# A change to a kernel

A Trainium2 kernel in raw Bass. Each change is traced through the code before it is run; then its result is given, and at the end why.

## The inputs

From the reference program:

~~~python
kernel_name = 'mk_xattn_ffn_d4_seqx_r4_e07c26'
~~~

The reference program's inputs, by name, type and shape:

~~~text
x: float32 [2, 1024, 256]
ctx_1024: float32 [2, 77, 256]
mask_BxSxS2_bk1: bool [2, 1024, 77]
mask_BxS2_bk0: bool [2, 77]
L0_xattn_Wq: float32 [16, 16, 64]
L0_xattn_bq: float32 [16, 64]
L0_xattn_Wk: float32 [16, 16, 64]
L0_xattn_bk: float32 [16, 64]
L0_xattn_Wv: float32 [16, 16, 64]
L0_xattn_bv: float32 [16, 64]
L0_xattn_Wo: float32 [256, 1024]
L0_xattn_bo: float32 [256]
L0_ffn_router_w: float32 [64, 256]
L0_ffn_w_gate: float32 [64, 256, 192]
L0_ffn_w_up: float32 [64, 256, 192]
L0_ffn_w_down: float32 [64, 192, 256]
L0_ffn_ws_gate_up: float32 [256, 384]
L0_ffn_ws_down: float32 [192, 256]
L1_xattn_Wq: float32 [256, 256]
L1_xattn_bq: float32 [256]
L1_xattn_Wk: float32 [256, 256]
L1_xattn_bk: float32 [256]
L1_xattn_Wv: float32 [256, 256]
L1_xattn_bv: float32 [256]
L1_xattn_Wo: float32 [256, 256]
L1_xattn_bo: float32 [256]
L1_ffn_wqkv: float32 [2, 256, 1536]
L1_ffn_q_scale: float32 [2, 64]
L1_ffn_k_scale: float32 [2, 64]
L1_ffn_wo: float32 [2, 512, 256]
L1_ffn_ln_g: float32 [2, 256]
L1_ffn_ln_b: float32 [2, 256]
L1_ffn_w1: float32 [2, 256, 1364]
L1_ffn_b1: float32 [2, 1364]
L1_ffn_w2: float32 [2, 682, 256]
L1_ffn_b2: float32 [2, 256]
L2_xattn_Wq: float32 [256, 256]
L2_xattn_bq: float32 [256]
L2_xattn_Wk: float32 [256, 256]
L2_xattn_bk: float32 [256]
L2_xattn_Wv: float32 [256, 256]
L2_xattn_bv: float32 [256]
L2_xattn_Wo: float32 [256, 256]
L2_xattn_bo: float32 [256]
L2_ffn_Wg: float32 [256, 8]
L2_ffn_W1: float32 [8, 256, 1024]
L2_ffn_b1: float32 [8, 1024]
L2_ffn_W2: float32 [8, 1024, 256]
L2_ffn_b2: float32 [8, 256]
L3_xattn_Wq: float32 [256, 1024]
L3_xattn_Wkv: float32 [256, 2048]
L3_xattn_Wo: float32 [1024, 256]
L3_xattn_bo: float32 [256]
L3_ffn_Wg: float32 [256, 8]
L3_ffn_bg: float32 [8]
L3_ffn_W1: float32 [8, 256, 1024]
L3_ffn_b1: float32 [8, 1024]
L3_ffn_W2: float32 [8, 1024, 256]
L3_ffn_b2: float32 [8, 256]
~~~

## The kernel

This version passes the check below. Parts that the changes do not touch are left out, as marked.

~~~python
from contextlib import ExitStack
import numpy as np
import concourse.bass as bass
from concourse import mybir
F32 = mybir.dt.float32
BF16 = mybir.dt.bfloat16
U8 = mybir.dt.uint8
U32 = mybir.dt.uint32
I32 = mybir.dt.int32
ALU = mybir.AluOpType
ACT = mybir.ActivationFunctionType
AX = mybir.AxisListType.X
P = 128
B, S, D = 2, 1024, 256
T = B * S // P
TB = S // P
J = 77
DC = D // P
# ... lines 19 to 22 left out
        self.sem, self.names, self.n = sem, names, len(names)
    def at(self, t, name):
        return (t + 2) * self.n + self.names.index(name) + 1
# ... lines 26 to 31 left out
def reuse(eng, sems, t, u, per=1):
# ... lines 33 to 55 left out
    def sb(self, name, shape, dt=F32):
        return self.ctx.enter_context(self.nc.sbuf_tensor(f"{self.name}_{name}", shape, dt))
    def pair(self, name, shape, dt=F32):
        return [self.sb(f"{name}{u}", shape, dt) for u in range(2)]
    def bank(self, name, width=512):
        return self.ctx.enter_context(self.nc.psum_tensor(f"{self.name}_{name}_bank", [P, width], F32))
    def sem(self, name):
        handle = self.k.stage_sems.enter_context(self.nc.semaphore(f"{self.name}_{name}"))
        self.k.stage_sem_numbers.append(handle.num)
        return handle
    def lasting_sems(self, name, n=2):
        return [self.k.ctx.enter_context(self.nc.semaphore(f"{self.name}_{name}{u}")) for u in range(n)]
    def sems(self, name, n=2):
        return [self.sem(f"{name}{u}") for u in range(n)]
    def steps(self, name, *names):
        return Steps(self.sem(name), *(names or (name,)))
# ... lines 72 to 139 left out
        j.row, j.rest, j.rest2 = (s.sb(a.name + x, [rows, cols]) for x in ("row", "rest", "rest2"))
# ... lines 141 to 145 left out
    a_ps, v_ps = [s.bank(f"a{i}") for i in range(3)], [s.bank(f"v{i}") for i in range(3)]
    projected, kv_done, bias_scaled = s.sem("projected"), s.sem("kvdone"), s.sem("bscaled")
    folded, row_copied, vw_made, vw_copied = s.sem("folded"), s.sem("rowcopied"), s.sem("vwmade"), s.sem("vwcopied")
    stored = s.sems("stored")
    bo_in, row_in, split, parts_out = s.sem("boin"), s.sem("rowin"), s.sem("split"), s.sem("partsout")
# ... lines 151 to 267 left out
        for xbuf, zeroed, n, tile in k.slot_buffers.values():
# ... lines 269 to 279 left out
            self.bias = s.sb("bias", [P, m.e])
# ... lines 281 to 285 left out
            self.w1 = s.sb("w1", [P, m.e, DC, m.hidden])
            self.b1, self.b2 = s.sb("b1", [P, m.e * hc]), s.sb("b2", [P, m.e, D])
# ... lines 288 to 313 left out
def load_x(nc, k, block, after=None):
# ... lines 315 to 319 left out
def attention(nc, k, a, d):
    first = a.name not in k.folded
    ahead = None
    if a.name in k.experts_after:
        ahead = k.ahead = Ahead(k, *k.experts_after[a.name])
    with ExitStack() as ctx:
# ... lines 326 to 335 left out
        before, k.uncombined = k.uncombined, None
# ... lines 337 to 342 left out
        nch, ngr = len(a.chunks), len(a.groups)
# ... lines 344 to 347 left out
        src = k.folded[a.name]
# ... lines 349 to 364 left out
        normed = s.steps("normed")
        turned = s.steps("turned")
        copied = s.steps("copied")
# ... lines 368 to 375 left out
        added = s.steps("added", "x", "stats")
# ... lines 377 to 379 left out
            dve_waited = s.sem("dvewaited")
# ... lines 381 to 383 left out
        if before:
            K = before.m.top
# ... lines 386 to 415 left out
                    def load(t, u):
                        sp.wait_ge(masking.sem, masking.at(t - 2, masking.names[-1]))
                        sp.dma_start(drop[u][:, :], d["mask"][bass.ts(t, P), :]).then_inc(mask_in[u], 16)
# ... lines 419 to 455 left out
                def norm(t, u):
                    if before:
                        dve.wait_ge(combined.sem, combined.at(t, "mean"))
                        dve.wait_ge(scaled_before.sem, scaled_before.at(t, "scaledbefore"))
                    dve.wait_ge(turned.sem, turned.at(t - 2, "turned"))
                    nc.vector.tensor_scalar(xn[u][:, :], row(k.x, t), col(k.mean, t), col(k.rstd, t),
                                            ALU.subtract, ALU.mult).then_inc(normed.sem, 1)
# ... lines 463 to 493 left out
                def add(t, u):
                    dve.wait_ge(mixed.sem, mixed.at(t, "mixed"))
                    nc.vector.tensor_tensor(row(k.x, t), row(k.x, t), out_ps[:, 0:D], ALU.add).then_inc(added.sem, 1)
                    dve.wait_ge(added.sem, added.at(t, "x"))
                    nc.vector.bn_stats(row(k.stats, t), row(k.x, t)).then_inc(added.sem, 1)
# ... lines 499 to 501 left out
                    dve.wait_ge(added.sem, added.at(t, "stats"))
# ... lines 503 to 543 left out
                    def power(t, u):
                        pool.wait_ge(renormed.sem, renormed.at(t, "eps"))
                        nc.gpsimd.tensor_tensor(col(k.rstd, t), col(k.var, t), k.minus_half[:, 0:1], ALU.pow).then_inc(powered.sem, 1)
# ... lines 547 to 555 left out
                        pool.wait_ge(combined.sem, combined.at(t, "eps"))
# ... lines 557 to 568 left out
                    act.wait_ge(turned.sem, turned.at(t, "turned"))
# ... lines 570 to 610 left out
                def turn(t, u):
                    pe.wait_ge(normed.sem, normed.at(t, "normed"))
                    pe.wait_ge(copied.sem, copied.at(t - 1, "copied"))
                    if ahead and (not isinstance(t, int) or t >= 6):
                        pe.wait_ge(recopied.sem, recopied.at(t - 6, "recopied"))
                    for c in range(DC):
                        last = nc.tensor.transpose(turned_ps[:, c * P:(c + 1) * P], xn[u][:, c * P:(c + 1) * P], k.ident[:, :])
                    last.then_inc(turned.sem, 1)
                def return_x(t, u):
                    pe.wait_ge(renormed.sem, renormed.at(t, "xm"))
                    pe.wait_ge(copied.sem, last_but(copied, t, 5, "copied"))
# ... lines 622 to 635 left out
                    pe.wait_ge(copied.sem, copied.at(t, "copied"))
# ... lines 637 to 688 left out
        self.name, self.e, self.top, self.hidden, self.cap, self.tile = name, e, top, hidden, cap, tile
# ... lines 690 to 697 left out
def route(nc, k, m, d, r):
    shared = m is M0
    E, K, G = m.e, m.top, m.group
    groups = T // G
    F = m.hidden
    HC, HP = 2, F // 2
    N = G * P
# ... lines 705 to 713 left out
        y_ps, pos_ps = [s.bank("y0"), s.bank("y1")], s.bank("pos")
# ... lines 715 to 717 left out
            gate, h_t = s.sb("gate", [HP, HC, N]), s.pair("ht", [HP, HC, N])
# ... lines 719 to 727 left out
        gu_made, gated, hidden, y_made, added = (s.steps(n) for n in ("gumade", "gated", "hidden", "ymade", "added"))
# ... lines 729 to 836 left out
                def hide(c, u):
                    dve.wait_ge(gated.sem, gated.at(c, "gated"))
                    dve.wait_ge(y_made.sem, y_made.at(c - 2, "ymade"))
                    nc.vector.tensor_tensor(h_t[u][:, :, :].rearrange("p h n -> p (h n)"), gate[:, :, :].rearrange("p h n -> p (h n)"),
                                            gu_ps[0:HP, 1024:2048], ALU.mult).then_inc(hidden.sem, 1)
                def add(c, u):
                    dve.wait_ge(y_made.sem, y_made.at(c, "ymade"))
                    for i in range(2):
                        xi = k.x[:, bass.ts(c * 2 + i, G // 2), :].rearrange("p t d -> p (t d)")
                        last = nc.vector.tensor_tensor(xi, xi, y_ps[i][:, 0:G // 2 * D], ALU.add)
                    last.then_inc(added.sem, 1)
# ... lines 848 to 862 left out
                    act.wait_ge(hidden.sem, hidden.at(c - 1, "hidden"))
# ... lines 864 to 871 left out
                    pe.wait_ge(hidden.sem, hidden.at(c - 1, "hidden"))
# ... lines 873 to 882 left out
                def down(c, u):
                    pe.wait_ge(hidden.sem, hidden.at(c, "hidden"))
                    pe.wait_ge(added.sem, added.at(c - 1, "added"))
                    for j in range(G):
                        for h in range(HC):
                            last = nc.tensor.matmul(y_ps[j // 2][:, j % 2 * D:(j % 2 + 1) * D], h_t[u][:, h, j * P:(j + 1) * P], wd[:, h, :],
                                                    start=h == 0, stop=h == HC - 1)
                    last.then_inc(y_made.sem, 1)
# ... lines 891 to 902 left out
def lay_out_slots(nc, k, m, r, pos_ps, scattered):
    E, K = m.e, m.top
    with ExitStack() as ctx:
        s = Scope(k, ctx, m.name + "s")
        up, whole = s.sb("up", [P, E], I32), s.sb("whole", [P, E], I32)
# ... lines 908 to 913 left out
        chain, normed, copied = s.sem("chain"), s.steps("normed"), s.steps("copied")
# ... lines 915 to 955 left out
                    pool.wait_ge(normed.sem, normed.at(t, "normed"))
                    pool.wait_ge(copied.sem, copied.at(t, "copied"))
# ... lines 958 to 964 left out
def narrow_experts(nc, k, m, d, r):
    F, HC = m.hidden, 2
    HP = F // HC
# ... lines 968 to 972 left out
        gate, h_t, y = s.pair("gate", [HP, 2, HC * P]), s.pair("ht", [HP, 2, HC * P]), s.pair("y", [P, 2, D])
        turned_ps, y_ps = [s.bank("turned0"), s.bank("turned1")], [s.bank("y0"), s.bank("y1")]
        gu_ps = [s.bank(f"gu{u}", 1024) for u in range(2)]
        x_in, wgu_in, wd_in, stored = s.sems("xin"), s.sems("wguin"), s.sems("wdin"), s.lasting_sems("stored")
        turned, copied, gu_made, gated, hidden = (s.steps(n) for n in ("turned", "copied", "gumade", "gated", "hidden"))
        y_made, y_copied = s.steps("ymade"), s.steps("ycopied")
# ... lines 979 to 987 left out
                    sp.wait_ge(turned.sem, turned.at(q - 2, "turned"))
# ... lines 989 to 992 left out
                    sp.wait_ge(y_made.sem, y_made.at(q - 2, "ymade"))
# ... lines 994 to 1007 left out
                def turn(q, u):
                    pe.wait_ge(x_in[u], nth(q, u))
                    pe.wait_ge(copied.sem, copied.at(q - 2, "copied"))
                    for c in range(DC):
                        for i in range(2):
                            o = (2 * c + i) * P
                            last = nc.tensor.transpose(turned_ps[u][:, o:o + P], xb[u][:, i, c * P:(c + 1) * P], k.ident[:, :])
                    last.then_inc(turned.sem, 1)
                def gate_up(q, u):
                    pe.wait_ge(wgu_in[u], nth(q, u))
                    pe.wait_ge(copied.sem, copied.at(q, "copied"))
                    pe.wait_ge(hidden.sem, hidden.at(q - 2, "hidden"))
# ... lines 1020 to 1026 left out
                def down(q, u):
                    pe.wait_ge(wd_in[u], nth(q, u))
                    pe.wait_ge(hidden.sem, hidden.at(q, "hidden"))
                    pe.wait_ge(y_copied.sem, y_copied.at(q - 2, "ycopied"))
                    for i in range(2):
                        for c in range(HC):
                            last = nc.tensor.matmul(y_ps[u][:, i * D:(i + 1) * D], h_t[u][:, i, c * P:(c + 1) * P], wd[u][:, i * HC + c, :],
                                                    start=c == 0, stop=c == HC - 1)
                    last.then_inc(y_made.sem, 1)
# ... lines 1036 to 1041 left out
                    act.wait_ge(turned.sem, turned.at(q, "turned"))
# ... lines 1043 to 1046 left out
                    act.wait_ge(hidden.sem, hidden.at(q - 2, "hidden"))
# ... lines 1048 to 1054 left out
                def hide(q, u):
                    dve.wait_ge(gated.sem, gated.at(q, "gated"))
                    dve.wait_ge(y_made.sem, y_made.at(q - 2, "ymade"))
                    nc.vector.tensor_tensor(h_t[u][:, :, :], gate[u][:, :, :],
                                            gu_ps[u][0:HP, :].rearrange("p (i f) -> p i f", i=2)[:, :, HC * P:], ALU.mult).then_inc(hidden.sem, 1)
                def copy_y(q, u):
                    dve.wait_ge(y_made.sem, y_made.at(q, "ymade"))
# ... lines 1062 to 1064 left out
def wide_experts(nc, k, m, d, r):
    HC, R = m.hidden // P, m.tile
    with ExitStack() as ctx:
        s = Scope(k, ctx, m.name + "e")
        xb, xt = s.pair("xb", [R, D]), s.pair("xt", [P, DC, R])
        w1 = s.pair("w1e", [P, DC, m.hidden])
        h_t, y = s.pair("ht", [P, HC, R]), s.pair("y", [R, D])
        turned_ps, y_ps = [s.bank("turned0"), s.bank("turned1")], [s.bank("y0"), s.bank("y1")]
        h_ps = [[s.bank(f"h{u}{half}") for half in range(2)] for u in range(2)]
        x_in, stored = s.sems("xin"), s.sems("stored")
        turned, copied, w1_copied = s.steps("turned"), s.steps("copied"), s.steps("w1copied")
        made, acted = s.steps("made", "0", "1"), s.steps("acted", "0", "1")
        y_made, y_added = s.steps("ymade"), s.steps("yadded")
# ... lines 1078 to 1081 left out
        with nc.Block() as block:
            @block.sync
            def _(sp):
# ... lines 1085 to 1087 left out
                def load(t, u):
                    sp.wait_ge(turned.sem, turned.at(t - 2, "turned"))
                    sp.dma_start(xb[u][:, :], r.xbuf[bass.ts(t, R), :]).then_inc(x_in[u], 16)
# ... lines 1091 to 1097 left out
            def _(pe):
# ... lines 1099 to 1102 left out
                def turn(t, u):
                    pe.wait_ge(x_in[u], nth(t, u))
                    pe.wait_ge(copied.sem, copied.at(t - 2, "copied"))
                    for c in range(DC):
                        last = nc.tensor.transpose(turned_ps[u][:, c * R:(c + 1) * R], xb[u][:, c * P:(c + 1) * P], k.ident[0:R, 0:R])
                    last.then_inc(turned.sem, 1)
                def up(t, u):
                    pe.wait_ge(copied.sem, copied.at(t, "copied"))
# ... lines 1111 to 1119 left out
                def down(t, u):
                    e = owner(pe, t)
                    pe.wait_ge(y_added.sem, y_added.at(t - 2, "yadded"))
                    for c in range(HC):
                        if c % 4 == 0:
                            pe.wait_ge(acted.sem, acted.at(t, f"{c // 4}"))
                        last = nc.tensor.matmul(y_ps[u][0:R, 0:D], h_t[u][:, c, :], r.w2[:, bass.ts(e, 1), c, :].rearrange("p o f -> p (o f)"),
                                                start=c == 0, stop=c == HC - 1)
                    last.then_inc(y_made.sem, 1)
                pipeline(pe, m.ntiles, (0, turn), (1, up), (2, down))
            @block.scalar
            def _(act):
                act.sem_inc(acted.sem, 2 * acted.n)
                act.wait_ge(r.ahead.weights_in, 16 * r.ahead.weights_n)
                def activate(t, u):
                    e = owner(act, t)
                    act.wait_ge(y_made.sem, y_made.at(t - 2, "ymade"))
                    for half in range(2):
                        act.wait_ge(made.sem, made.at(t, f"{half}"))
                        for i in range(4):
                            last = nc.scalar.activation(h_t[u][:, 4 * half + i, :], h_ps[u][half][:, i * R:(i + 1) * R], m.act,
                                                        bias=r.ahead.b1[:, bass.ds(e * HC + (4 * half + i), 1)])
# ... lines 1142 to 1149 left out
                    dve.wait_ge(turned.sem, turned.at(t, "turned"))
# ... lines 1151 to 1159 left out
                    dve.wait_ge(y_made.sem, y_made.at(t, "ymade"))
# ... lines 1161 to 1163 left out
def combine(nc, k, m, r, jobs):
    K = m.top
    G = 8 // K
    with ExitStack() as ctx:
# ... lines 1168 to 1172 left out
        copied = s.steps("copied")
        added = s.steps("added", *(f"{i}" for i in range(K)), "stats")
# ... lines 1175 to 1178 left out
                    pool.wait_ge(copied.sem, copied.at(g, "copied"))
# ... lines 1180 to 1230 left out
        r.ahead = k.ahead
        r.xbuf, r.zeroed, r.nzero, _ = k.slot_buffers[m.name]
        r.ybuf = nc.dram_tensor(f"{m.name}_ybuf", (m.rows, D), F32, kind="Internal").ap()
        r.iota, r.before, r.ones = k.iota, k.before, k.ones
# ... lines 1235 to 1243 left out
            r.w2 = s.sb("w2", [P, m.e, m.hidden // P, D])
# ... lines 1245 to 1258 left out
LH, LD = 8, 64
INNER = LH * LD
HID = 682
HID_CHUNKS = [(c, min(P, HID - c)) for c in range(0, HID, P)]
# ... lines 1263 to 1265 left out
def y_row(a, t):
    return row(a, t + (t // TB + 1))
def y_shift(sp, h, y, t, sem):
    half = D // 2
    here, before = t + (t // TB + 1), t + t // TB
    sp.dma_start(h[:, 0:half], y[:, bass.ts(here, 1), 0:half].rearrange("p o d -> p (o d)")).then_inc(sem, 16)
    sp.dma_start(h[1:P, half:D], y[0:P - 1, bass.ts(here, 1), half:D].rearrange("p o d -> p (o d)")).then_inc(sem, 16)
    sp.dma_start(h[0:1, half:D], y[P - 1:P, bass.ts(before, 1), half:D].rearrange("p o d -> p (o d)")).then_inc(sem, 16)
def local_attention(nc, k, d, l, y_in, y_out, lo):
    with ExitStack() as ctx:
# ... lines 1276 to 1284 left out
        mx, nb, total, inv = s.pair("mx", [P, LH]), s.pair("nb", [P, LH]), s.pair("total", [P, LH]), s.pair("inv", [P, LH])
# ... lines 1286 to 1289 left out
        loaded, ready, h_in = s.sem("loaded"), s.sem("ready"), s.sems("hin")
        turned, copied = s.steps("turned"), s.steps("copied")
# ... lines 1292 to 1301 left out
        o_turned, o_copied, made, added = s.steps("oturned"), s.steps("ocopied"), s.steps("made"), s.steps("added")
        nload = 4 + 4
        with nc.Block() as block:
            @block.sync
            def _(sp):
                for u in range(2):
                    sp.sem_inc(h_in[u], 16)
                def load(t, u):
                    sp.wait_ge(turned.sem, turned.at(t - 2, "turned"))
                    y_shift(sp, h[u], y_in, t, h_in[u])
                    if isinstance(t, int) and t == 0:
                        for i, n in enumerate(("cosq", "sinq", "cosk", "sink")):
                            sp.dma_start(tables[i][:, :, :], d[n].rearrange("(w p) e -> p w e", p=P)).then_inc(loaded, 16)
                        for i, n in enumerate(("qs", "qs_turned", "ks", "ks_turned")):
                            sp.dma_start(scales[:, i, :], d[n][l].partition_broadcast(P)).then_inc(loaded, 16)
                    if isinstance(t, int) and t == 1:
                        lo.load_forward(sp, l)
                pipeline(sp, T, (0, load), peel=2)
            @block.gpsimd
            def _(pool):
                pool.sem_inc(powered.sem, 2)
                pool.wait_ge(ready, 2)
                def power(t, u):
                    pool.wait_ge(roped.sem, roped.at(t, "clamp"))
                    nc.gpsimd.tensor_tensor(inv_norm[u][:, :], clamped[u][:, :], k.minus_half[:, :], ALU.pow).then_inc(powered.sem, 1)
                pipeline(pool, T, (0, power))
            @block.vector
            def _(dve):
# ... lines 1330 to 1341 left out
                def rope(t, u):
# ... lines 1343 to 1350 left out
                    for i, (n, ps) in enumerate((("q", q_ps), ("k", k_ps))):
                        src = ps[:, :].rearrange("p (h e) -> p h e", h=LH)
# ... lines 1353 to 1382 left out
                def add(t, u):
                    dve.wait_ge(made.sem, made.at(t, "made"))
                    nc.vector.tensor_tensor(y_row(y_out, t), y_row(y_in, t), v_ps[:, 0:D], ALU.add).then_inc(added.sem, 1)
                pipeline(dve, T, (1, maxima), (2, add), (0, rope), (1, scale_o))
            @block.scalar
            def _(act):
# ... lines 1389 to 1404 left out
                def exp(t, u):
                    act.wait_ge(p_turned.sem, p_turned.at(t - 2, "3"))
                    act.wait_ge(o_scaled.sem, o_scaled.at(t - 2, "inv"))
                    for j, pair in enumerate(SCORE_BANKS):
                        act.wait_ge(maxed.sem, maxed.at(t, f"bias{j}"))
                        for i, hh in enumerate(pair):
                            last = nc.scalar.activation(probs[u][:, hh, :], score_ps[j][:, i * 2 * P:(i + 1) * 2 * P], ACT.Exp,
                                                        bias=nb[u][:, hh:hh + 1], scale=inv_norm[u][:, hh:hh + 1],
                                                        accum_out=total[u][:, hh:hh + 1])
                        last.then_inc(exped.sem, 1)
                def square(t, u):
                    for i, (n, ps) in enumerate((("q", q_ps), ("k", k_ps))):
                        act.wait_ge(projected.sem, projected.at(t, n))
                        act.wait_ge(roped.sem, roped.at(t - 2, "ssk"))
                        nc.scalar.activation(squares[u][:, i, :], ps[:, :], ACT.Square).then_inc(squared.sem, 1)
# ... lines 1420 to 1425 left out
                def copy_v(t, u):
                    act.wait_ge(projected.sem, projected.at(t, "v"))
                    act.wait_ge(mixed.sem, mixed.at(t - 1, "mixed"))
                    nc.scalar.copy(v[u][:, :], v_ps[:, :]).then_inc(v_copied.sem, 1)
                pipeline(act, T, (1, copy_qk), (2, copy_o), (0, copy_h), (1, exp), (0, square), (1, copy_p), (0, copy_v))
            @block.tensor
            def _(pe):
                for st in (turned, projected, qk_turned, scored, p_turned, mixed, o_turned, made):
                    pe.sem_inc(st.sem, 2 * st.n)
                pe.wait_ge(lo.attention_in[l], 32)
                pe.wait_ge(ready, 2)
                def turn(t, u):
                    pe.wait_ge(h_in[u], (t - u) * 24 + 64)
                    pe.wait_ge(o_scaled.sem, o_scaled.at(t - 2, "o"))
                    for c in range(DC):
                        last = nc.tensor.transpose(c_ps[:, c * P:(c + 1) * P], h[u][:, c * P:(c + 1) * P], k.ident[:, :])
                    last.then_inc(turned.sem, 1)
                def project(t, u):
                    pe.wait_ge(copied.sem, copied.at(t, "copied"))
                    for i, ps in enumerate((q_ps, k_ps, v_ps)):
                        if i < 2:
                            pe.wait_ge(qk_copied.sem, qk_copied.at(t - 1, "qk"[i]))
                        else:
                            pe.wait_ge(added.sem, added.at(t - 2, "added"))
# ... lines 1450 to 1461 left out
                def score(t, u):
# ... lines 1463 to 1468 left out
                    for j0 in (0, 2):
                        for i in range(2):
                            for j in (j0, j0 + 1):
                                hh = SCORE_BANKS[j][i]
                                p0 = LD * (hh % 2)
                                for w, kt in enumerate((k_t[1 - u], k_t[u])):
                                    c0 = i * 2 * P + w * P
# ... lines 1476 to 1479 left out
                def turn_p(t, u):
                    for j, pair in enumerate(SCORE_BANKS):
                        pe.wait_ge(exped.sem, exped.at(t, f"{j}"))
                        for i, hh in enumerate(pair):
                            for w in range(2):
                                c0 = i * 2 * P + w * P
                                last = nc.tensor.transpose(score_ps[j][:, c0:c0 + P], probs[u][:, hh, w * P:(w + 1) * P], k.ident[:, :])
                        last.then_inc(p_turned.sem, 1)
                def mix(t, u):
                    pe.wait_ge(v_copied.sem, v_copied.at(t, "vcopied"))
                    pe.wait_ge(copied.sem, copied.at(t + 1, "copied") if not isinstance(t, int) or t + 1 < T else copied.at(t, "copied"))
# ... lines 1491 to 1497 left out
                def turn_o(t, u):
                    pe.wait_ge(o_scaled.sem, o_scaled.at(t, "o"))
                    pe.wait_ge(v_copied.sem, v_copied.at(t + 1, "vcopied") if not isinstance(t, int) or t + 1 < T else v_copied.at(t, "vcopied"))
                    for c in range(4):
                        last = nc.tensor.transpose(v_ps[:, c * P:(c + 1) * P], o[u][:, c * P:(c + 1) * P], k.ident[:, :])
                    last.then_inc(o_turned.sem, 1)
                def output(t, u):
                    pe.wait_ge(o_copied.sem, o_copied.at(t, "ocopied"))
                    for c in range(4):
                        last = nc.tensor.matmul(v_ps[:, 0:D], o_t[u][:, c, :], wo[:, c, :], start=c == 0, stop=c == 3)
                    last.then_inc(made.sem, 1)
                pipeline(pe, T, (1, turn_qk), (2, turn_o), (0, turn), (1, score), (2, output), (0, project), (1, turn_p), (1, mix))
# ... lines 1510 to 1580 stand in the diff
                    dve.wait_ge(h_in[u], (t - u) * 24 + 64)
                    nc.vector.bn_stats(st6[u][:, :], h[u][:, :]).then_inc(normed.sem, 1)
                    done("stats")
                    stand_alone(dve, dve_waited)
                    nc.vector.bn_aggr(mv[u][:, :], st6[u][:, :]).then_inc(normed.sem, 1)
                    done("aggr")
                    nc.vector.tensor_scalar(ve[u][:, :], mv[u][:, 1:2], LN_EPS, None, ALU.add).then_inc(normed.sem, 1)
# ... lines 1588 to 1673 stand in the diff
        s = Scope(k, ctx, "lo")
        lo = Shared()
        y = s.pair("y", [P, T + B, D])
        lo.shut, lo.ident16 = s.sb("shut", [P, 2, 4 * P], BF16), s.sb("ident16", [P, P], BF16)
        loaded, ready = s.sem("loaded"), s.sem("ready")
        shut_f = s.sb("shutf", [P, 2, 4 * P])
# ... lines 1680 to 1686 stand in the diff
            sp.dma_start(lo.wo[:, :, :], d["wo"][l].rearrange("(c p) n -> p c n", p=P)).then_inc(lo.attention_in[l], 16)
        def load_forward(sp, l):
            sem, whole = lo.forward_in[l], nch - 1
            sp.dma_start(lo.w1[:, :, :], d["w1"][l].rearrange("(c p) n -> p c n", p=P)).then_inc(sem, 16)
            sp.dma_start(lo.w2[:, 0:whole, :], d["w2"][l, 0:whole * P].rearrange("(c p) n -> p c n", p=P)).then_inc(sem, 16)
            sp.dma_start(lo.w2[0:HID - whole * P, whole, :], d["w2"][l, whole * P:HID]).then_inc(sem, 16)
# ... lines 1693 to 1699 stand in the diff
            def _(sp):
                sp.dma_start(shut_f[:, :, :], d["shut"]).then_inc(loaded, 16)
                load_attention(sp, 0)
            @block.vector
            def _(dve):
                for u in range(2):
                    for b in range(B):
                        nc.vector.memset(y[u][:, b * (TB + 1), :], 0.0).then_inc(ready, 1)
                nc.vector.tensor_copy(lo.ident16[:, :], k.ident[:, :]).then_inc(ready, 1)
                dve.wait_ge(loaded, 16)
                nc.vector.tensor_copy(lo.shut[:, :, :], shut_f[:, :, :]).then_inc(ready, 1)
                for t in range(T):
                    nc.vector.tensor_scalar(y[0][:, t + t // TB + 1, :], k.x[:, t, :], k.mean[:, t:t + 1], k.rstd[:, t:t + 1],
                                            ALU.subtract, ALU.mult).then_inc(ready, 1)
# ... lines 1714 to 1717 left out
def local_tables():
    f = np.float32
    half = np.arange(0, LD, 2, dtype=f)
# ... lines 1721 to 1725 left out
    power = ((t - f(S // 2)) / f(P // 2)).astype(f)
# ... lines 1727 to 1736 left out
def program(nc, d, out, stages=None):
    with ExitStack() as ctx:
# ... lines 1739 to 1756 left out
        k.slot_buffers, zeroed = {}, s.lasting_sems("zeroed", 3)
        for m, sem in zip((M0, M2, M3), zeroed):
# ... lines 1759 to 1761 left out
        with nc.Block() as block:
            @block.sync
            def _(sp):
                sp.dma_start(k.ident[:, :], d["ident"]).then_inc(loaded, 16)
# ... lines 1766 to 1802 left out
att_stage(ATTENTIONS[2])
STAGES.append(("m2", lambda nc, k, d: experts(nc, k, M2, d)))
att_stage(ATTENTIONS[3])
STAGES.append(("m3", lambda nc, k, d: experts(nc, k, M3, d)))
def block_diagonal(w, heads, a, b):
    out = np.zeros((heads, a, heads, b), w.dtype)
    for h in range(heads):
        out[h, :, h, :] = w[h]
# ... lines 1811 to 1816 stand in the diff
        "x": i["x"].reshape(B * S, D),
        "ctx_t": i["ctx_1024"].reshape(B * J, D).T,
        "ident": np.eye(P, dtype=np.float32),
        "iota": np.tile(np.arange(64, dtype=np.float32), (P, 1)),
        "before": np.triu(np.ones((P, P), np.float32), 1),
    }
    def att(a, wq, wk, wv, wo, bq, bk, bv, bo, mask=None):
        n = a.nslot
        o[a.name] = {
            "wq": by_slot(wq.T, n), "wk": wk, "wv": wv, "wo": by_slot(wo, n),
            "bq": bq.reshape(n, -1).T, "bk": bk.reshape(n, -1).T, "bv": bv.reshape(n, -1).T, "bo": bo.reshape(1, D),
# ... lines 1828 to 1839 left out
    o["m0"] = {
        "wr": i["L0_ffn_router_w"].T, "sgu": i["L0_ffn_ws_gate_up"], "sd": i["L0_ffn_ws_down"],
        "gu": np.concatenate([i["L0_ffn_w_gate"], i["L0_ffn_w_up"]], axis=2).reshape(M0.e * D, -1),
        "down": i["L0_ffn_w_down"].reshape(-1, D),
    }
    for m, n in ((M2, "L2"), (M3, "L3")):
        o[m.name] = {
            "wr": i[f"{n}_ffn_Wg"], "w1": i[f"{n}_ffn_W1"], "w2": i[f"{n}_ffn_W2"],
            "b1": i[f"{n}_ffn_b1"].reshape(-1, P).T, "b2": i[f"{n}_ffn_b2"].reshape(-1),
        }
    o["m2"]["owner"] = (np.arange(M2.ntiles, dtype=np.int32) // (M2.ntiles // M2.e))[None, :]
    o["m3"]["bg"] = i["L3_ffn_bg"]
# ... lines 1852 to 1858 stand in the diff
        **local_tables(),
    }
    return o
def declare(nc, o, arrays, prefix="in"):
    d = {}
    for name, a in o.items():
        if isinstance(a, dict):
            d[name] = declare(nc, a, arrays, f"{prefix}_{name}")
        else:
            a = np.ascontiguousarray(a)
            arrays[f"{prefix}_{name}"] = a
            d[name] = nc.dram_tensor(f"{prefix}_{name}", a.shape, mybir.dt.from_np(a.dtype), kind="ExternalInput").ap()
# ... lines 1871 to 1881 left out
~~~

## The check

Each version is built for the chip and then run in the instruction-level simulator with its race detector on. The run must end, and the outputs must be finite and agree with the reference within bounds. A version can fail by a data race, a semaphore race, a deadlock, NaN or inf, wrong values, a read of memory that it has not written, or a refusal by the build. The simulator fills memory that was never written with NaN and refuses most reads of bytes that still belong to an earlier tile. The race detector takes semaphore waits and drains, with what follows from them, as order. Queue order serves between TensorE's matmuls and transposes, except in the row-tile case below; on another engine it does not order a compute instruction's write after an earlier compute instruction's read, whatever the distance. It also counts as data races, when nothing orders them, two engines on one PSUM bank and 32-partition quadrant, reads included; two matmuls from different row tiles of one tiling mode into one bank and quadrant; and two Pool instructions in which different Q7 cores both read or both write the same 16 partitions, the cores being counted from each operand's start partition. A wait on an engine's compute instruction covers its earlier compute instructions. Most reads of SBUF or PSUM bytes last written under another tensor's name are refused, padding included.

## Change 1, to the kernel above

~~~diff
--- before.py
+++ after.py
@@ -1510,71 +1510,51 @@
 def local_feed_forward(nc, k, d, l, y_in, y_out, lo):
     with ExitStack() as ctx:
         s = Scope(k, ctx, f"lf{l}")
-        nch = len(HID_CHUNKS)
-        nb = nch // 2
-        w1g = s.sb("w1g", [P, DC, 2 * HID])
+        nch, ngr, W = len(HID_CHUNKS), T // 4, 4 * P
+        whole, rest = nch - 1, HID - (nch - 1) * P
+        tail = 64 + rest
         w1, w2, gain, offset, b1 = lo.w1, lo.w2, lo.gain, lo.offset, lo.b1
-        bias = s.sb("bias", [P, 2 * nch])
-        rest, rest2 = s.sb("rest", [1, D]), s.sb("rest2", [1, D])
-        b2 = [s.sb(f"b2part{i}", [1, D], BF16) for i in range(3)]
-        ones = s.sb("ones", [1, P], BF16)
-        h, z, z_t = s.pair("h", [P, D]), s.pair("z", [P, D]), s.pair("zt", [P, DC, P])
+        w1g, w1x = s.sb("w1g", [P, DC, 2 * whole + 1, P]), s.sb("w1x", [P, DC, P])
+        bias = s.sb("bias", [P, 2 * whole + 1])
+        h, z, z_t = s.pair("h", [P, D]), s.pair("z", [P, D]), s.pair("zt", [P, DC, W])
         st6, mv, ve, rstd = s.pair("st", [P, 6]), s.pair("mv", [P, 2]), s.pair("ve", [P, 1]), s.pair("rstd", [P, 1])
-        gelu, hid_t = s.pair("gelu", [P, nch, P]), s.pair("hidt", [P, nch, P])
-        banks = [[s.bank(f"m{u}{i}") for i in range(nb)] for u in range(2)]
-        t_ps, y_ps = s.bank("t"), s.bank("y")
-        folded, biased, split, h_in, dve_waited = s.sem("folded"), s.sem("biased"), s.sem("split"), s.sems("hin"), s.sem("dvewaited")
-        normed = s.steps("normed", "stats", "aggr", "eps", "z")
+        gelu = s.pair("gelu", [P, W])
+        hid_t = s.pair("hidt", [P, nch, W])
+        a_ps, g_ps = [s.bank(f"a{u}") for u in range(2)], [s.bank(f"g{u}") for u in range(2)]
+        t_ps, y_ps = [s.bank(f"t{u}") for u in range(2)], [s.bank(f"y{u}") for u in range(2)]
+        zeroed, folded, biased, h_in, dve_waited = s.sem("zeroed"), s.sem("folded"), s.sem("biased"), s.sems("hin"), s.sem("dvewaited")
+        normed = s.steps("normed", "stats", "aggr", "eps")
+        zed = s.steps("zed")
         powered, turned, copied = s.steps("powered"), s.steps("turned"), s.steps("copied")
-        made, gated, hidden = (s.steps(n, *"012") for n in ("made", "gated", "hidden"))
+        made, gated, hidden = s.steps("made", "g", "a"), s.steps("gated"), s.steps("hidden")
         y_made, added = s.steps("ymade"), s.steps("added", *(["y"] if l == 0 else ["y", "x", "stats"]))
-        def column(c, half):
-            c0, n = HID_CHUNKS[c]
-            return half * HID + c0, n
+        nfold = 2 * DC * 2 + 2
         with nc.Block() as block:
             @block.sync
             def _(sp):
                 for u in range(2):
                     sp.sem_inc(h_in[u], 16)
-                def load(t, u):
-                    sp.wait_ge(normed.sem, normed.at(t - 2, "z"))
-                    y_shift(sp, h[u], y_in, t, h_in[u])
-                    if isinstance(t, int) and t == 0 and l == 0:
+                for t in range(T):
+                    sp.wait_ge(zed.sem, zed.at(t - 2, "zed"))
+                    y_shift(sp, h[t % 2], y_in, t, h_in[t % 2])
+                    if t == 0 and l == 0:
                         lo.load_attention(sp, 1)
-                pipeline(sp, T, (0, load), peel=2)
             @block.gpsimd
             def _(pool):
                 pool.sem_inc(powered.sem, 2)
                 def power(t, u):
                     pool.wait_ge(normed.sem, normed.at(t, "eps"))
                     nc.gpsimd.tensor_tensor(rstd[u][:, :], ve[u][:, :], k.minus_half[:, 0:1], ALU.pow).then_inc(powered.sem, 1)
-                pipeline(pool, T, (0, power))
+                for t in range(T):
+                    power(t, t % 2)
             @block.vector
             def _(dve):
-                for st in (normed, hidden, added):
+                for st in (normed, zed, hidden, added):
                     dve.sem_inc(st.sem, 2 * st.n)
-                dve.wait_ge(lo.forward_in[l], 16 * lo.forward_n)
-                nc.vector.memset(bias[:, :], 0.0).then_inc(folded, 1)
-                nc.vector.memset(ones[:, :], 1.0).then_inc(folded, 1)
-                for c in range(DC):
-                    nc.vector.tensor_scalar(w1g[:, c, :], w1[:, c, :], gain[:, c:c + 1], None, ALU.mult).then_inc(folded, 1)
-                dve.wait_ge(folded, 2)
-                dve.wait_ge(biased, 1)
-                for half in range(2):
-                    c0, n = nch * half, HID_CHUNKS[-1][1]
-                    nc.vector.tensor_tensor(bias[:, c0:c0 + nch - 1], b1[:, c0:c0 + nch - 1], y_ps[:, c0:c0 + nch - 1], ALU.add).then_inc(folded, 1)
-                    nc.vector.tensor_tensor(bias[0:n, c0 + nch - 1:c0 + nch], b1[0:n, c0 + nch - 1:c0 + nch],
-                                            y_ps[0:n, c0 + nch - 1:c0 + nch], ALU.add).then_inc(folded, 1)
-                nc.vector.tensor_copy(b2[0][:, :], lo.b2[:, :]).then_inc(split, 1)
-                dve.wait_ge(split, 1)
-                nc.vector.tensor_tensor(rest[:, :], lo.b2[:, :], b2[0][:, :], ALU.subtract).then_inc(split, 1)
-                dve.wait_ge(split, 2)
-                nc.vector.tensor_copy(b2[1][:, :], rest[:, :]).then_inc(split, 1)
-                dve.wait_ge(split, 3)
-                nc.vector.tensor_tensor(rest2[:, :], rest[:, :], b2[1][:, :], ALU.subtract).then_inc(split, 1)
-                dve.wait_ge(split, 4)
-                nc.vector.tensor_copy(b2[2][:, :], rest2[:, :]).then_inc(split, 1)
-                dve.wait_ge(folded, 8)
+                nc.vector.memset(w1x[:, :, :], 0.0).then_inc(zeroed, 1)
+                nc.vector.memset(w1g[:, :, 2 * whole, :], 0.0).then_inc(zeroed, 1)
+                for u in range(2):
+                    nc.vector.memset(hid_t[u][0:64, whole, :], 1.0).then_inc(zeroed, 1)
                 def stats(t, u):
                     def done(name):
                         dve.wait_ge(normed.sem, normed.at(t, name))
@@ -1588,86 +1568,147 @@
                 def norm(t, u):
                     dve.wait_ge(powered.sem, powered.at(t, "powered"))
                     dve.wait_ge(turned.sem, turned.at(t - 2, "turned"))
-                    nc.vector.tensor_scalar(z[u][:, :], h[u][:, :], mv[u][:, 0:1], rstd[u][:, 0:1], ALU.subtract, ALU.mult).then_inc(normed.sem, 1)
-                def hide(t, u):
-                    dve.wait_ge(y_made.sem, y_made.at(t - 2, "ymade"))
-                    for i in range(nb):
-                        dve.wait_ge(gated.sem, gated.at(t, f"{i}"))
-                        for x in range(2):
-                            c = 2 * i + x
-                            n = HID_CHUNKS[c][1]
-                            last = nc.vector.scalar_tensor_tensor(hid_t[u][0:n, c, :], banks[u][i][0:n, (2 + x) * P:(3 + x) * P], bias[0:n, c:c + 1],
-                                                                  gelu[u][0:n, c, :], ALU.add, ALU.mult)
-                        last.then_inc(hidden.sem, 1)
-                def add(t, u):
+                    nc.vector.tensor_scalar(z[u][:, :], h[u][:, :], mv[u][:, 0:1], rstd[u][:, 0:1], ALU.subtract, ALU.mult).then_inc(zed.sem, 1)
+                def hide(g, c):
+                    p, n = g * nch + c, HID_CHUNKS[c][1]
+                    dve.wait_ge(gated.sem, gated.at(p, "gated"))
+                    if c == 0 and g >= 2:
+                        dve.wait_ge(y_made.sem, y_made.at(4 * (g - 2) + 3, "ymade"))
+                    nc.vector.scalar_tensor_tensor(hid_t[g % 2][0:n, c, :], a_ps[p % 2][0:n, :], bias[0:n, 2 * c:2 * c + 1],
+                                                   gelu[p % 2][0:n, :], ALU.add, ALU.mult).then_inc(hidden.sem, 1)
+                def add(t):
                     dve.wait_ge(y_made.sem, y_made.at(t, "ymade"))
-                    nc.vector.tensor_tensor(y_row(y_out, t), y_row(y_in, t), y_ps[:, 0:D], ALU.add).then_inc(added.sem, 1)
+                    nc.vector.tensor_tensor(y_row(y_out, t), y_row(y_in, t), y_ps[t % 2][:, 0:D], ALU.add).then_inc(added.sem, 1)
                     if l == 1:
                         dve.wait_ge(added.sem, added.at(t, "y"))
                         nc.vector.tensor_tensor(row(k.x, t), row(k.x, t), y_row(y_out, t), ALU.add).then_inc(added.sem, 1)
                         dve.wait_ge(added.sem, added.at(t, "x"))
                         nc.vector.bn_stats(row(k.stats, t), row(k.x, t)).then_inc(added.sem, 1)
-                pipeline(dve, T, (0, stats), (0, norm), (4, add), (2, hide))
+                stats(0, 0)
+                stats(1, 1)
+                norm(0, 0)
+                dve.wait_ge(lo.forward_in[l], 16 * lo.forward_n)
+                dve.wait_ge(zeroed, 4)
+                nc.vector.tensor_copy(w1x[:, :, 0:rest], w1[:, :, whole * P:HID]).then_inc(folded, 1)
+                nc.vector.tensor_copy(w1x[:, :, 64:tail], w1[:, :, HID + whole * P:2 * HID]).then_inc(folded, 1)
+                stats(2, 0)
+                norm(1, 1)
+                for c in range(DC):
+                    for half in range(2):
+                        nc.vector.tensor_scalar(w1g[:, c, half:2 * whole:2, :],
+                                                w1[:, c, half * HID:half * HID + whole * P].rearrange("p (i n) -> p i n", n=P),
+                                                gain[:, c:c + 1], None, ALU.mult).then_inc(folded, 1)
+                        nc.vector.tensor_scalar(w1g[:, c, 2 * whole, 64 * half:64 * half + rest],
+                                                w1[:, c, half * HID + whole * P:(half + 1) * HID],
+                                                gain[:, c:c + 1], None, ALU.mult).then_inc(folded, 1)
+                stats(3, 1)
+                norm(2, 0)
+                norm(3, 1)
+                dve.wait_ge(biased, 1)
+                nc.vector.tensor_tensor(bias[:, 0:2 * whole], b1[:, 0:2 * whole], y_ps[0][:, 0:2 * whole], ALU.add).then_inc(folded, 1)
+                nc.vector.tensor_tensor(bias[0:tail, 2 * whole:2 * whole + 1], b1[0:tail, 2 * whole:2 * whole + 1],
+                                        y_ps[0][0:tail, 2 * whole:2 * whole + 1], ALU.add).then_inc(folded, 1)
+                dve.wait_ge(folded, nfold + 2)
+                for g in range(ngr):
+                    ahead = g + 1 < ngr
+                    for c in range(nch):
+                        t = 4 * (g + 1) + c
+                        if ahead and c < 4:
+                            stats(t, t % 2)
+                        hide(g, c)
+                        if ahead and c < 4:
+                            norm(t, t % 2)
+                        if g >= 1 and c >= 2:
+                            add(4 * (g - 1) + c - 2)
+                for t in range(T - 4, T):
+                    add(t)
             @block.scalar
             def _(act):
                 for st in (copied, gated):
                     act.sem_inc(st.sem, 2 * st.n)
-                act.wait_ge(folded, 8)
-                def copy_z(t, u):
+                def copy_z(t):
                     act.wait_ge(turned.sem, turned.at(t, "turned"))
-                    act.wait_ge(made.sem, made.at(t - 2, "2"))
-                    nc.scalar.copy(z_t[u][:, :, :], t_ps[:, 0:D].rearrange("p (c n) -> p c n", c=DC)).then_inc(copied.sem, 1)
-                def gate(t, u):
-                    act.wait_ge(hidden.sem, hidden.at(t - 2, "2"))
-                    for i in range(nb):
-                        act.wait_ge(made.sem, made.at(t, f"{i}"))
-                        for x in range(2):
-                            c = 2 * i + x
-                            n = HID_CHUNKS[c][1]
-                            last = nc.scalar.activation(gelu[u][0:n, c, :], banks[u][i][0:n, x * P:(x + 1) * P], ACT.Gelu,
-                                                        bias=bias[0:n, nch + c:nch + c + 1])
-                        last.then_inc(gated.sem, 1)
-                pipeline(act, T, (0, copy_z), (1, gate))
+                    if t >= 8:
+                        act.wait_ge(made.sem, made.at((t // 4 - 2) * nch + whole, "a"))
+                    nc.scalar.copy(z_t[t // 4 % 2][:, :, t % 4 * P:(t % 4 + 1) * P],
+                                   t_ps[t % 2][:, 0:D].rearrange("p (c n) -> p c n", c=DC)).then_inc(copied.sem, 1)
+                def gate(g, c):
+                    p, n = g * nch + c, HID_CHUNKS[c][1]
+                    act.wait_ge(made.sem, made.at(p, "g" if c < whole else "a"))
+                    act.wait_ge(hidden.sem, hidden.at(p - 2, "hidden"))
+                    if c < whole:
+                        src, b = g_ps[p % 2][:, :], bias[:, 2 * c + 1:2 * c + 2]
+                    else:
+                        src, b = a_ps[p % 2][64:tail, :], bias[64:tail, 2 * whole:2 * whole + 1]
+                    act.wait_ge(made.sem, made.at(p, "a"))
+                    nc.scalar.activation(gelu[p % 2][0:n, :], src, ACT.Gelu, bias=b).then_inc(gated.sem, 1)
+                for t in range(4):
+                    copy_z(t)
+                act.wait_ge(folded, nfold + 2)
+                for g in range(ngr):
+                    for c in range(nch):
+                        gate(g, c)
+                        if g + 1 < ngr and 1 <= c <= 4:
+                            copy_z(4 * (g + 1) + c - 1)
             @block.tensor
             def _(pe):
                 for st in (turned, made, y_made):
                     pe.sem_inc(st.sem, 2 * st.n)
+                def turn(t):
+                    pe.wait_ge(zed.sem, zed.at(t, "zed"))
+                    pe.wait_ge(copied.sem, copied.at(t - 2, "copied"))
+                    for c in range(DC):
+                        last = nc.tensor.transpose(t_ps[t % 2][:, c * P:(c + 1) * P], z[t % 2][:, c * P:(c + 1) * P], k.ident[:, :])
+                    last.then_inc(turned.sem, 1)
+                def up(g, c):
+                    p = g * nch + c
+                    if c == 0:
+                        pe.wait_ge(copied.sem, copied.at(4 * g + 3, "copied"))
+                    pe.wait_ge(hidden.sem, hidden.at(p - 2, "hidden"))
+                    if c < whole:
+                        for i, ps in ((2 * c + 1, g_ps[p % 2]), (2 * c, a_ps[p % 2])):
+                            for dc in range(DC):
+                                last = nc.tensor.matmul(ps[:, :], w1g[:, dc, i, :], z_t[g % 2][:, dc, :], start=dc == 0, stop=dc == DC - 1)
+                            last.then_inc(made.sem, 1)
+                    else:
+                        for dc in range(DC):
+                            last = nc.tensor.matmul(a_ps[p % 2][:, :], w1g[:, dc, 2 * whole, :], z_t[g % 2][:, dc, :],
+                                                    start=dc == 0, stop=dc == DC - 1)
+                        last.then_inc(made.sem, 2)
+                def down(t):
+                    g, j = t // 4, t % 4
+                    pe.wait_ge(added.sem, added.at(t - 2, "y"))
+                    for c, (c0, n) in enumerate(HID_CHUNKS):
+                        pe.wait_ge(hidden.sem, hidden.at(g * nch + c, "hidden"))
+                        n += c == whole
+                        last = nc.tensor.matmul(y_ps[t % 2][:, 0:D], hid_t[g % 2][0:n, c, j * P:(j + 1) * P], w2[0:n, c, :], start=c == 0, stop=c == whole)
+                    last.then_inc(y_made.sem, 1)
+                turn(0)
                 pe.wait_ge(lo.forward_in[l], 16 * lo.forward_n)
-                for half in range(2):
+                pe.wait_ge(zeroed, 4)
+                pe.wait_ge(folded, 2)
+                for i in range(2 * whole + 1):
+                    for dc in range(DC):
+                        if i < 2 * whole:
+                            c0, n = i % 2 * HID + i // 2 * P, P
+                            lhs = w1[:, dc, c0:c0 + P]
+                        else:
+                            lhs, n = w1x[:, dc, 0:tail], tail
+                        last = nc.tensor.matmul(y_ps[0][0:n, i:i + 1], lhs, offset[:, dc:dc + 1], start=dc == 0, stop=dc == DC - 1)
+                last.then_inc(biased, 1)
+                for t in range(1, 4):
+                    turn(t)
+                pe.wait_ge(folded, nfold + 2)
+                for g in range(ngr):
                     for c in range(nch):
-                        c0, n = column(c, half)
-                        for dc in range(DC):
-                            last = nc.tensor.matmul(y_ps[0:n, half * nch + c:half * nch + c + 1], w1[:, dc, c0:c0 + n], offset[:, dc:dc + 1],
-                                                    start=dc == 0, stop=dc == DC - 1)
-                last.then_inc(biased, 1)
-                pe.wait_ge(folded, 8)
-                pe.wait_ge(split, 5)
-                def turn(t, u):
-                    pe.wait_ge(normed.sem, normed.at(t, "z"))
-                    pe.wait_ge(copied.sem, copied.at(t - 1, "copied"))
-                    for c in range(DC):
-                        last = nc.tensor.transpose(t_ps[:, c * P:(c + 1) * P], z[u][:, c * P:(c + 1) * P], k.ident[:, :])
-                    last.then_inc(turned.sem, 1)
-                def up(t, u):
-                    pe.wait_ge(copied.sem, copied.at(t, "copied"))
-                    for i in range(nb):
-                        pe.wait_ge(hidden.sem, hidden.at(t - 2, f"{i}"))
-                        for q in range(4):
-                            c0, n = column(2 * i + q % 2, 1 - q // 2)
-                            for dc in range(DC):
-                                last = nc.tensor.matmul(banks[u][i][0:n, q * P:(q + 1) * P], w1g[:, dc, c0:c0 + n], z_t[u][:, dc, :],
-                                                        start=dc == 0, stop=dc == DC - 1)
-                        last.then_inc(made.sem, 1)
-                def down(t, u):
-                    pe.wait_ge(added.sem, added.at(t - 1, "y"))
-                    for i in range(3):
-                        nc.tensor.matmul(y_ps[:, 0:D], ones[:, :], b2[i][:, :], start=i == 0, stop=False)
-                    for c, (c0, n) in enumerate(HID_CHUNKS):
-                        if c % 2 == 0:
-                            pe.wait_ge(hidden.sem, hidden.at(t, f"{c // 2}"))
-                        last = nc.tensor.matmul(y_ps[:, 0:D], hid_t[u][0:n, c, :], w2[0:n, c, :], start=False, stop=c == nch - 1)
-                    last.then_inc(y_made.sem, 1)
-                pipeline(pe, T, (0, turn), (3, down), (1, up))
+                        up(g, c)
+                        if 1 <= c <= 4:
+                            if g + 1 < ngr:
+                                turn(4 * (g + 1) + c - 1)
+                            if g >= 1:
+                                down(4 * (g - 1) + c - 1)
+                for t in range(T - 4, T):
+                    down(t)
 def local_layers(nc, k, d):
     norm_scales(nc, k)
     with ExitStack() as ctx:
@@ -1680,7 +1721,7 @@
         lo.wqkv, lo.wo = s.sb("wqkv", [P, DC, 3 * INNER]), s.sb("wo", [P, INNER // P, D])
         nch = len(HID_CHUNKS)
         lo.w1, lo.w2 = s.sb("w1", [P, DC, 2 * HID]), s.sb("w2", [P, nch, D])
-        lo.gain, lo.offset, lo.b1, lo.b2 = s.sb("gain", [P, DC]), s.sb("offset", [P, DC]), s.sb("b1", [P, 2 * nch]), s.sb("b2", [1, D])
+        lo.gain, lo.offset, lo.b1 = s.sb("gain", [P, DC]), s.sb("offset", [P, DC]), s.sb("b1", [P, 2 * nch - 1])
         lo.attention_in, lo.forward_in, lo.forward_n = s.sems("attentionin"), s.sems("forwardin"), 7
         def load_attention(sp, l):
             sp.dma_start(lo.wqkv[:, :, :], d["wqkv"][l].rearrange("(c p) n -> p c n", p=P)).then_inc(lo.attention_in[l], 16)
@@ -1693,7 +1734,7 @@
             sp.dma_start(lo.gain[:, :], d["gain"][l]).then_inc(sem, 16)
             sp.dma_start(lo.offset[:, :], d["offset"][l]).then_inc(sem, 16)
             sp.dma_start(lo.b1[:, :], d["b1"][l]).then_inc(sem, 16)
-            sp.dma_start(lo.b2[:, :], d["b2"][l:l + 1]).then_inc(sem, 16)
+            sp.dma_start(lo.w2[HID - whole * P:HID - whole * P + 1, whole, :], d["b2"][l:l + 1]).then_inc(sem, 16)
         lo.load_attention, lo.load_forward = load_attention, load_forward
         with nc.Block() as block:
             @block.sync
@@ -1811,6 +1852,13 @@
     return out.reshape(heads * a, heads * b)
 def by_slot(m, n):
     return m.reshape(n, m.shape[0] // n, -1).transpose(1, 0, 2)
+def feed_forward_bias(b):
+    whole = HID // P
+    out = np.zeros((2, P, 2 * whole + 1), b.dtype)
+    for half in range(2):
+        out[:, :, half:2 * whole:2] = b[:, half, 0:whole * P].reshape(2, whole, P).transpose(0, 2, 1)
+        out[:, 64 * half:64 * half + HID - whole * P, 2 * whole] = b[:, half, whole * P:]
+    return out
 def lay_out(i):
     a0, a1, a2, a3 = ATTENTIONS
     o = {
@@ -1852,7 +1900,7 @@
     lf = {n: i[f"L1_ffn_{n}"] for n in ("wqkv", "q_scale", "k_scale", "wo", "ln_g", "ln_b", "w1", "b1", "w2", "b2")}
     o["local"] = {
         **{n: lf[n] for n in ("wqkv", "wo", "w1", "w2", "b2")},
-        "b1": np.pad(lf["b1"].reshape(2, 2, HID), ((0, 0), (0, 0), (0, -HID % P))).reshape(2, -1, P).transpose(0, 2, 1),
+        "b1": feed_forward_bias(lf["b1"].reshape(2, 2, HID)),
         "qs": lf["q_scale"], "qs_turned": np.roll(lf["q_scale"], LD // 2, axis=1),
         "ks": lf["k_scale"], "ks_turned": np.roll(lf["k_scale"], LD // 2, axis=1),
         "gain": lf["ln_g"].reshape(2, DC, P).transpose(0, 2, 1), "offset": lf["ln_b"].reshape(2, DC, P).transpose(0, 2, 1),
~~~

### Trace

1. Hunks in order.
 - Hunk 1 replaces the setup of `local_feed_forward`. Tokens are grouped by four (`W`=512). New or reshaped: `w1g` [P,2,11,128], `w1x`, `bias` [P,11], `z_t`, `gelu`, `hid_t`, banks a0-1, g0-1, t0-1, y0-1, sems `zeroed` and `zed`; `normed` has 3 names, `made` 2. Sync and Pool loops become Python loops.
 - Hunk 2 rewrites `norm`, `hide`, `add` and the Vector, Scalar and Tensor programs.
 - Hunk 3 drops `lo.b2` and narrows `lo.b1` to 11 columns.
 - Hunk 4 loads b2 into row 42 of `lo.w2` chunk 5.
 - Hunks 5 and 6 add the host layout `feed_forward_bias`.

2. Constants. HID=682, so nch=6, whole=5, rest=42, tail=106, T=16, ngr=4, `nfold`=2·2·2+2=10. Banks: 2+2+2+2=8, the full PSUM; the old code also had 6+2=8. A [P,512] fp32 tile is one 2 KiB bank, and each up matmul has N=512, the legal maximum.

3. Bias layout. Old: half 1 went through Gelu and half 0 multiplied. New: index 2c+h is half h; `up` puts 2c+1 into `g_ps` and 2c into `a_ps`; `gate` uses column 2c+1 and `hide` 2c. Host `out[:, :, half:10:2]` takes (2,128,5), which matches. Tail column 10: half 0 in rows 0-41, half 1 in 64-105, both on the host and in `w1g[:, c, 10, 64*half:...]`. The offset product uses c0 = i%2*682 + i//2*128, or `w1x` with halves at 0 and 64. All three agree. The stepped output 0,2,4,6,8 (or 1,3,5,7,9) has 5 blocks of 128, equal to the 640-column input view.

4. Are all bytes of the tail written? `w1x` and `w1g[:, :, 10, :]` are memset to 0; Vector waits `zeroed` 4 (2+2 memsets) before overwriting parts. Tensor waits `zeroed` 4 itself. `b1` is loaded over all rows, so `bias[0:106,10]` has no hole: rows 42-63 of `y_ps[0]` column 10 come from zero weights. `bias` rows past 105 of that column are never read.

5. b2 as row 42. `hid_t[u][0:64, 5, :]` is 1.0; `hide` at c=5 overwrites rows 0-41 only. `down` takes n=43: `hid_t[0:43]` against `w2[0:43]`, whose row 42 is the new DMA from a [1,256] source. DMAs on `forward_in`: w1, w2 twice, gain, offset, b1, b2 = 7 = `forward_n`, and Vector waits 112. Tensor reads `w2` after its own wait on 112.

6. `folded`. Two copies make 2; four pairs of scalings make 10; two bias adds make 12 = `nfold + 2`. Tensor waits 2 for the `w1x` product and 12 before `up`; Scalar 12 before `gate`. `down(0)` overwrites `y_ps[0]` after 12, hence after Vector's bias reads.

7. Steps arithmetic: at(t,name)=(t+2)n+index+1, seeded 2n. `made`: p adds 2; at c=5 one matmul adds 2 through `then_inc(made.sem, 2)`. at(5,"a")=16; 4+2·6=16, correct. Is an increment of 2 legal? The Trainium skill's overview says compute semaphores go up by 1, as against 16 for DMA. It reads as the contrast to DMA's 16 rather than as an encoding bound, yet it does not settle whether the builder takes 2. This stays a residual risk of refusal. No printed line shows a refusal.

8. Does `hide` reach `a_ps` safely without waiting on `made`? It waits `gated.at(p)`, and `gate` waited `made.at(p, "a")` on every c. That line closes the order Tensor to Scalar to Vector. At c=5 both engines read one bank, in rows 64-105 and 0-41, and `gated` separates them in time anyway.

9. Rewrites of `a_ps`, `g_ps` and `gelu`: `up(p)` waits hidden(p-2), which implies gated(p-2); `gate(p)` waits hidden(p-2) too. `hid_t[g%2]`: at g=2, c=0 the wait is y_made(3), the last reader of group 0. `z_t`: copy_z(8) waits made(5,"a"), the last `up` of group 0. `y_ps`: down(t) waits added(t-2,"y"). `t_ps`: turn(t) waits copied(t-2). Each reuse carries a wait.

10. With stats(1) now ahead of norm(0), are `mv`, `ve`, `rstd` and `h` safe? bn_aggr(2) overwrites mv[0] read by norm(0). stats(2) waits h_in[0] ≥ 112 (16+48+48), and that load waited zed(0), the completion of norm(0). So order runs through the DMA. `ve[0]`: norm(0) waited powered(0). `rstd[0]`: power(2) follows eps(2), after the same chain. `normed` counts only stats instructions, in t order, so moving norm to `zed` keeps at() true: eps(0) brings 9, bn_stats(1) brings 10 = at(1,"stats").

11. Deadlock, prologue. Vector: stats0, stats1, norm0, copies, stats2, norm1, scalings, stats3, norm2 (turned 0), norm3 (turned 1), wait biased. Tensor: turn0 (zed 0), wait folded 2, bias products, turn1 to 3. turn1 needs zed(1), issued without any need of Tensor beyond turn0. turn2 needs copied(0), from Scalar's first copies. No cycle.

12. Deadlock, g=0: Tensor up0, up1, turn4, up2, turn5, up3, turn6, up4, turn7, up5. turn4 needs zed(4), after hide(0,0), fed by up0. turn5 needs hide(0,1), fed by up1. turn6 needs zed(6): hide(0,2) by up2, norm(6) by turned(4). Scalar: gate0, gate1, copy4, gate2, copy5, in the matching order. g=1: turn8, down0, up2: down0 needs hidden(5), already issued; add(0) comes at c=2, down(2) at c=3 needs added(0). down(3) at c=4 needs added(1), issued at c=3 after hide(1,3), fed by up(1,3) earlier. Last trip: g=3 skips turns; down 8-11, then down 12-15 and add 12-15 alternate, down(14) needing added(12). It drains.

13. Legality. `gate` at c=5 reads PSUM and bias from partition 64 and writes `gelu` at 0, 42 rows, within the upper half. `scalar_tensor_tensor` has one PSUM input and SBUF operands starting at 0. The bias adds have one PSUM input. K=43 against K=128 in `y_ps` start at the same row 0, so no different row tiles of one mode meet.

14. Space. `z_t` +6144, `hid_t` +18432, `w1x` +1024, `w1g` +352, `gelu` −2048, removed rows −3840 (with `b2`, `ones`): about 20 KiB more. The local buffers seen come to roughly 77 KiB, this scope to about 52 KiB, `k.x` to 16 KiB; the hidden rest cannot be totalled, but room of tens of KiB remains. The helper `stand_alone` is unseen; its call is unchanged.

15. Weighing. No race, cycle or wrong index was found. The riskiest new access is Vector's read of `a_ps` in `hide`, closed by `act.wait_ge(made.sem, made.at(p, "a"))`. What remains is the increment of 2 on a matmul and unseen space. The forecast is that the version will pass.

Verdict before the run: it passes the check (chance of passing: 84 in 100).

### Result

The version passed the check. It also gave the right result on a Trainium2 chip.

## Why change 1 passed

A near version failed with a data race:

~~~text
PsumBankConflict: PSUM bank conflict (core 0): PE WRITE(lf0_t_bank) and the earlier Activation READ(lf0_t_bank) both use PSUM bank 6, partitions 0-31, and nothing orders them: the earlier instruction is Activation instruction #1048 and engine PE is only synchronized with Activation instructions through #1047.
Prior Instruction I-7409 : ACT TensorCopy wait:S[lf0_turned]>=3 out=[dt.float32@lf0_zt0_set:[[1024, 128], [512, 2], [1, 128]]] in=[dt.float32@lf0_t_bank_set:[[512, 128], [1, 256]]]  update:S[lf0_copied]++1
[cut]
~~~

From that version to this one (the hunks that bear on the fault; 6 others are left out):

~~~diff
--- before.py
+++ after.py
@@ -1519,8 +1519,8 @@
         h, z, z_t = s.pair("h", [P, D]), s.pair("z", [P, D]), s.pair("zt", [P, DC, W])
         st6, mv, ve, rstd = s.pair("st", [P, 6]), s.pair("mv", [P, 2]), s.pair("ve", [P, 1]), s.pair("rstd", [P, 1])
-        gelu = [s.sb(f"gelu{i}", [P, W]) for i in range(3)]
+        gelu = s.pair("gelu", [P, W])
         hid_t = s.pair("hidt", [P, nch, W])
-        a_ps, g_ps = [s.bank(f"a{i}") for i in range(3)], [s.bank(f"g{i}") for i in range(3)]
-        t_ps, y_ps = s.bank("t"), s.bank("y")
+        a_ps, g_ps = [s.bank(f"a{u}") for u in range(2)], [s.bank(f"g{u}") for u in range(2)]
+        t_ps, y_ps = [s.bank(f"t{u}") for u in range(2)], [s.bank(f"y{u}") for u in range(2)]
         zeroed, folded, biased, h_in, dve_waited = s.sem("zeroed"), s.sem("folded"), s.sem("biased"), s.sems("hin"), s.sem("dvewaited")
         normed = s.steps("normed", "stats", "aggr", "eps")
@@ -1530,8 +1530,4 @@
         y_made, added = s.steps("ymade"), s.steps("added", *(["y"] if l == 0 else ["y", "x", "stats"]))
         nfold = 2 * DC * 2 + 2
-        def t_half(t):
-            return t_ps[:, t % 2 * D:(t % 2 + 1) * D]
-        def y_half(t):
-            return y_ps[:, t % 2 * D:(t % 2 + 1) * D]
         with nc.Block() as block:
             @block.sync
@@ -1636,15 +1632,15 @@
                         act.wait_ge(made.sem, made.at((t // 4 - 2) * nch + whole, "a"))
                     nc.scalar.copy(z_t[t // 4 % 2][:, :, t % 4 * P:(t % 4 + 1) * P],
-                                   t_half(t).rearrange("p (c n) -> p c n", c=DC)).then_inc(copied.sem, 1)
+                                   t_ps[t % 2][:, 0:D].rearrange("p (c n) -> p c n", c=DC)).then_inc(copied.sem, 1)
                 def gate(g, c):
                     p, n = g * nch + c, HID_CHUNKS[c][1]
                     act.wait_ge(made.sem, made.at(p, "g" if c < whole else "a"))
-                    act.wait_ge(hidden.sem, hidden.at(max(p - 3, -2), "hidden"))
+                    act.wait_ge(hidden.sem, hidden.at(p - 2, "hidden"))
                     if c < whole:
-                        src, b = g_ps[p % 3][:, :], bias[:, 2 * c + 1:2 * c + 2]
+                        src, b = g_ps[p % 2][:, :], bias[:, 2 * c + 1:2 * c + 2]
                     else:
-                        src, b = a_ps[p % 3][64:tail, :], bias[64:tail, 2 * whole:2 * whole + 1]
+                        src, b = a_ps[p % 2][64:tail, :], bias[64:tail, 2 * whole:2 * whole + 1]
                     act.wait_ge(made.sem, made.at(p, "a"))
-                    nc.scalar.activation(gelu[p % 3][0:n, :], src, ACT.Gelu, bias=b).then_inc(gated.sem, 1)
+                    nc.scalar.activation(gelu[p % 2][0:n, :], src, ACT.Gelu, bias=b).then_inc(gated.sem, 1)
                 for t in range(4):
                     copy_z(t)
@@ -1663,5 +1659,5 @@
                     pe.wait_ge(copied.sem, copied.at(t - 2, "copied"))
                     for c in range(DC):
-                        last = nc.tensor.transpose(t_half(t)[:, c * P:(c + 1) * P], z[t % 2][:, c * P:(c + 1) * P], k.ident[:, :])
+                        last = nc.tensor.transpose(t_ps[t % 2][:, c * P:(c + 1) * P], z[t % 2][:, c * P:(c + 1) * P], k.ident[:, :])
                     last.then_inc(turned.sem, 1)
                 def up(g, c):
~~~

The change is most easily broken at the reuse of the transpose bank. Of Scalar's copies, `turn(t)` waits only for `copied.at(t - 2, "copied")`, so Scalar may still be reading the result of t-1 while Tensor writes the result of t. The line that keeps this right is `t_ps, y_ps = [s.bank(f"t{u}") for u in range(2)], ...`, with `t_ps[t % 2]` in both `turn` and `copy_z`. Tokens t and t-1 then sit in different banks, and the token that last used a bank is exactly the one the wait names.

The near version had one bank, `s.bank("t")`, split by `t_half` into column halves under the same wait. I-7409 waits for `turned` >= 3. With one step name that is (0 + 2) * 1 + 0 + 1, so it is `copy_z(0)`. The Tensor write is likely `turn(1)`, which the message does not name: it waits for `copied.at(-1)` = 2, which the seed of 2 already meets. So nothing orders it after `copy_z(0)`, as "only synchronized with Activation instructions through #1047" says.

The deciding rule is in the message and in the Trainium skill's page on PSUM: two engines in one bank and quadrant collide even at disjoint columns.

The trace in hindsight. The forecast was right. Step 9 decided it: "turn(t) waits copied(t-2)" over two `t_ps` banks. It did not spell out that the lag of two matches `t % 2`, which is what the near version lost.

Step 14 is slightly high in "local buffers seen come to roughly 77 KiB": recounted, the printed buffers of the `lo` scope come to about 75 KiB. Its "this scope to about 52 KiB" is right for the buffers of `local_feed_forward`.

Step 14 also rested on left-out lines for the remaining space and for `stand_alone`. The result settles its space doubt, and step 7's doubt whether `then_inc(made.sem, 2)` would be refused.

When a change lets Tensor write PSUM under a wait that lags two tokens behind the reader, check that successive tokens use different banks or quadrants, or that a wait covers the bank's last reader; without such a wait column halves of one bank are not enough, because the conflict is counted by bank and quadrant.
